# Reordering the query-preparation steps in the attention schedules of the scalar and vector engines

A Trainium2 kernel in raw Bass, reviewed for correctness before it was run.

## The reference

~~~python
import numpy as np
import jax
import jax.numpy as jnp
def _softmax(x, axis=-1):
    return jax.nn.softmax(x, axis=axis)
def _gelu(x):
    return jax.nn.gelu(x, approximate=True)
def _silu(x):
    return jax.nn.silu(x)
def _sigmoid(x):
    return jax.nn.sigmoid(x)
def _layernorm(x, axis=-1, eps=1e-05):
    m = jnp.mean(x, axis=axis, keepdims=True)
    v = jnp.var(x, axis=axis, keepdims=True)
    return (x - m) / jnp.sqrt(v + eps)
def _scatter_add(tgt, idx, src, axis=0):
    return tgt.at[idx].add(src)
def _segment_sum(src, seg, n):
    return jax.ops.segment_sum(src, seg, n)
kernel_name = 'mk_seq_preln_d1_jaxref_r8_d210f3'
def setup_inputs(seed: int=0):
    np.random.seed(seed)
    _w = jnp.asarray
    def _L0_attn_setup():
        import jax, jax.numpy as jnp
        import numpy as np
        B, S, HID = (2, 256, 256)
        NH, DN, DR, DV, RANK = (16, 128, 64, 128, 64)
        DQK = DN + DR
        SCALE = DQK ** (-0.5)
        EPS = 1e-05
        def _rope(x, theta):
            x1, x2 = (x[..., 0::2], x[..., 1::2])
            c, s = (jnp.cos(theta), jnp.sin(theta))
            return jnp.stack([x1 * c - x2 * s, x1 * s + x2 * c], axis=-1).reshape(x.shape)
        def _layernorm(x, gamma, beta):
            mu = jnp.mean(x, axis=-1, keepdims=True)
            var = jnp.var(x, axis=-1, keepdims=True)
            return (x - mu) * jax.lax.rsqrt(var + EPS) * gamma + beta
        key = jax.random.key(seed)
        ks = jax.random.split(key, 8)
        def xavier(k, fan_in, fan_out, gain=1.0):
            lim = gain * np.sqrt(6.0 / (fan_in + fan_out))
            return jax.random.uniform(k, (fan_in, fan_out), jnp.float32, -lim, lim)
        return {'hidden_states': jax.random.normal(ks[0], (B, S, HID), jnp.float32), 'freqs_cis': jax.random.uniform(ks[1], (S, DR // 2), jnp.float32) * 2.0 * np.pi, 'Wq': xavier(ks[2], HID, NH * DQK), 'Wkv_a': xavier(ks[3], HID, RANK + DR), 'kv_gamma': jnp.ones((RANK,), jnp.float32), 'kv_beta': jnp.zeros((RANK,), jnp.float32), 'Wkv_b': xavier(ks[4], RANK, NH * (DN + DV)), 'Wout': xavier(ks[5], NH * DV, HID, gain=1.0 / np.sqrt(2.0))}
    _L0_attn_in = _L0_attn_setup()
    def _L0_ffn_setup():
        import jax, jax.numpy as jnp
        import numpy as np
        B, S, D = (4, 64, 256)
        E, K, H = (8, 2, 176)
        HS = 2 * 176
        ALPHA = 0.001
        W_SCALE = 0.02
        def _moe_forward(hidden_states, gate_w, w_gate, w_up, w_down, sw_gate, sw_up, sw_down):
            b, s, d = hidden_states.shape
            x = hidden_states.reshape(-1, d)
            T = x.shape[0]
            logits = x @ gate_w
            scores = jax.nn.softmax(logits, axis=-1)
            topk_w, topk_idx = jax.lax.top_k(scores, K)
            mask = jax.nn.one_hot(topk_idx, E, dtype=scores.dtype).sum(axis=1)
            ce = mask.mean(axis=0)
            Pi = scores.mean(axis=0)
            aux_loss = (Pi * ce * E).sum() * ALPHA
            comb = jnp.zeros((T, E), dtype=x.dtype)
            comb = comb.at[jnp.arange(T)[:, None], topk_idx].add(topk_w)
            g = jax.nn.silu(jnp.einsum('td,edh->teh', x, w_gate)) * jnp.einsum('td,edh->teh', x, w_up)
            routed = jnp.einsum('teh,ehd,te->td', g, w_down, comb)
            shared = jax.nn.silu(x @ sw_gate) * (x @ sw_up) @ sw_down
            out = (routed + shared).reshape(b, s, d)
            return (out, aux_loss)
        key = jax.random.key(seed)
        ks = jax.random.split(key, 8)
        rn = lambda k, sh: jax.random.normal(k, sh, dtype=jnp.float32)
        return {'hidden_states': rn(ks[0], (B, S, D)), 'gate_w': rn(ks[1], (D, E)) * W_SCALE, 'w_gate': rn(ks[2], (E, D, H)) * W_SCALE, 'w_up': rn(ks[3], (E, D, H)) * W_SCALE, 'w_down': rn(ks[4], (E, H, D)) * W_SCALE, 'sw_gate': rn(ks[5], (D, HS)) * W_SCALE, 'sw_up': rn(ks[6], (D, HS)) * W_SCALE, 'sw_down': rn(ks[7], (HS, D)) * W_SCALE}
    _L0_ffn_in = _L0_ffn_setup()
    _d = {'L0_attn_hidden_states': _L0_attn_in['hidden_states'], 'L0_attn_freqs_cis': _L0_attn_in['freqs_cis'], 'L0_attn_Wq': _L0_attn_in['Wq'], 'L0_attn_Wkv_a': _L0_attn_in['Wkv_a'], 'L0_attn_kv_gamma': _L0_attn_in['kv_gamma'], 'L0_attn_kv_beta': _L0_attn_in['kv_beta'], 'L0_attn_Wkv_b': _L0_attn_in['Wkv_b'], 'L0_attn_Wout': _L0_attn_in['Wout'], 'L0_ffn_gate_w': _L0_ffn_in['gate_w'], 'L0_ffn_w_gate': _L0_ffn_in['w_gate'], 'L0_ffn_w_up': _L0_ffn_in['w_up'], 'L0_ffn_w_down': _L0_ffn_in['w_down'], 'L0_ffn_sw_gate': _L0_ffn_in['sw_gate'], 'L0_ffn_sw_up': _L0_ffn_in['sw_up'], 'L0_ffn_sw_down': _L0_ffn_in['sw_down']}
    _x0 = _d['L0_attn_hidden_states']
    _d['L0_attn_hidden_states'] = jax.random.normal(jax.random.fold_in(jax.random.key(seed), 1), (8, 256, 256), dtype=_x0.dtype)
    del _x0
    return _d
def reference(L0_attn_hidden_states, L0_attn_freqs_cis, L0_attn_Wq, L0_attn_Wkv_a, L0_attn_kv_gamma, L0_attn_kv_beta, L0_attn_Wkv_b, L0_attn_Wout, L0_ffn_gate_w, L0_ffn_w_gate, L0_ffn_w_up, L0_ffn_w_down, L0_ffn_sw_gate, L0_ffn_sw_up, L0_ffn_sw_down):
    def _L0_attn_ref(hidden_states, freqs_cis, Wq, Wkv_a, kv_gamma, kv_beta, Wkv_b, Wout):
        import jax, jax.numpy as jnp
        import numpy as np
        B, S, HID = (2, 256, 256)
        NH, DN, DR, DV, RANK = (16, 128, 64, 128, 64)
        DQK = DN + DR
        SCALE = DQK ** (-0.5)
        EPS = 1e-05
        def _rope(x, theta):
            x1, x2 = (x[..., 0::2], x[..., 1::2])
            c, s = (jnp.cos(theta), jnp.sin(theta))
            return jnp.stack([x1 * c - x2 * s, x1 * s + x2 * c], axis=-1).reshape(x.shape)
        def _layernorm(x, gamma, beta):
            mu = jnp.mean(x, axis=-1, keepdims=True)
            var = jnp.var(x, axis=-1, keepdims=True)
            return (x - mu) * jax.lax.rsqrt(var + EPS) * gamma + beta
        b, s, _ = hidden_states.shape
        max_len = freqs_cis.shape[0]
        pos = jnp.arange(s) % max_len
        theta = freqs_cis[pos]
        q = (hidden_states @ Wq).reshape(b, s, NH, DQK)
        q_nope, q_rope = (q[..., :DN], q[..., DN:])
        q_rope = _rope(q_rope, theta[None, :, None, :])
        kv = hidden_states @ Wkv_a
        kv_c, k_rope = (kv[..., :RANK], kv[..., RANK:])
        k_rope = _rope(k_rope, theta[None, :, :])
        kv_c = _layernorm(kv_c, kv_gamma, kv_beta)
        kvb = (kv_c @ Wkv_b).reshape(b, s, NH, DN + DV)
        k_nope, v = (kvb[..., :DN], kvb[..., DN:])
        k = jnp.concatenate([k_nope, jnp.broadcast_to(k_rope[:, :, None, :], (b, s, NH, DR))], axis=-1)
        q = jnp.concatenate([q_nope, q_rope], axis=-1)
        scores = jnp.einsum('bthd,bshd->btsh', q, k) * SCALE
        weights = jax.nn.softmax(scores.astype(jnp.float32), axis=2).astype(q.dtype)
        attn = jnp.einsum('btsh,bshd->bthd', weights, v).reshape(b, s, NH * DV)
        return attn @ Wout
    def _L0_ffn_ref(hidden_states, gate_w, w_gate, w_up, w_down, sw_gate, sw_up, sw_down):
        import jax, jax.numpy as jnp
        import numpy as np
        B, S, D = (4, 64, 256)
        E, K, H = (8, 2, 176)
        HS = 2 * 176
        ALPHA = 0.001
        W_SCALE = 0.02
        def _moe_forward(hidden_states, gate_w, w_gate, w_up, w_down, sw_gate, sw_up, sw_down):
            b, s, d = hidden_states.shape
            x = hidden_states.reshape(-1, d)
            T = x.shape[0]
            logits = x @ gate_w
            scores = jax.nn.softmax(logits, axis=-1)
            topk_w, topk_idx = jax.lax.top_k(scores, K)
            mask = jax.nn.one_hot(topk_idx, E, dtype=scores.dtype).sum(axis=1)
            ce = mask.mean(axis=0)
            Pi = scores.mean(axis=0)
            aux_loss = (Pi * ce * E).sum() * ALPHA
            comb = jnp.zeros((T, E), dtype=x.dtype)
            comb = comb.at[jnp.arange(T)[:, None], topk_idx].add(topk_w)
            g = jax.nn.silu(jnp.einsum('td,edh->teh', x, w_gate)) * jnp.einsum('td,edh->teh', x, w_up)
            routed = jnp.einsum('teh,ehd,te->td', g, w_down, comb)
            shared = jax.nn.silu(x @ sw_gate) * (x @ sw_up) @ sw_down
            out = (routed + shared).reshape(b, s, d)
            return (out, aux_loss)
        out, _aux = _moe_forward(hidden_states, gate_w, w_gate, w_up, w_down, sw_gate, sw_up, sw_down)
        return out
    x = L0_attn_hidden_states
    x = x + _L0_attn_ref(_layernorm(x, axis=-1), L0_attn_freqs_cis, L0_attn_Wq, L0_attn_Wkv_a, L0_attn_kv_gamma, L0_attn_kv_beta, L0_attn_Wkv_b, L0_attn_Wout)
    x = x + _L0_ffn_ref(_layernorm(x, axis=-1), L0_ffn_gate_w, L0_ffn_w_gate, L0_ffn_w_up, L0_ffn_w_down, L0_ffn_sw_gate, L0_ffn_sw_up, L0_ffn_sw_down)
    return x
_drawn_inputs = setup_inputs
def setup_inputs(seed=0):
    import zlib
    import numpy as np
    out = dict(_drawn_inputs(seed))
    spreads = {'L0_attn_kv_gamma': (1.0, 0.6), 'L0_attn_kv_beta': (0.0, 0.415)}
    factors = {'L0_attn_freqs_cis': 8.0,
     'L0_attn_Wq': 8.0,
     'L0_attn_Wkv_a': 4.793,
     'L0_ffn_gate_w': 8.0,
     'L0_ffn_w_gate': 8.0,
     'L0_ffn_w_up': 8.0,
     'L0_ffn_w_down': 8.0,
     'L0_ffn_sw_gate': 2.881,
     'L0_ffn_sw_up': 2.851,
     'L0_ffn_sw_down': 2.845}
    for name, (base, spread) in spreads.items():
        noise = np.random.default_rng([zlib.crc32(name.encode()), seed]).standard_normal(out[name].shape)
        drawn = base * np.exp(spread * noise) if base else spread * noise
        out[name] = jnp.asarray(drawn.astype(out[name].dtype))
    for name, factor in factors.items():
        out[name] = (out[name] * factor).astype(out[name].dtype)
    return out
~~~

## The kernel before

This version passed the check below.

Parts that the change does not touch are left out, as marked.

~~~python
from contextlib import ExitStack
import concourse.bass as bass
from concourse import mybir
F32 = mybir.dt.float32
F32R = mybir.dt.float32r
ALU = mybir.AluOpType
ACT = mybir.ActivationFunctionType
AX = mybir.AxisListType
P = 128
B, S, D = 8, 256, 256
NT = S // P
KD = D // P
NH, DN, DR, DV, RANK = 16, 128, 64, 128, 64
DQK = DN + DR
NP = NH // 2
HR = DR // 2
E, H = 8, 176
EH = E * H
HS = 2 * H
ER = EH // P
ES = -(-HS // P)
CH = ES + ER
LO = 32
CK = LO + E
TOP = 2
SCALE = float(DQK) ** -0.5
EPS = 1e-5
STAGE = 6
WO = 4
TW = 2 * P + 3 * RANK
# ... lines 31 to 42 left out
class AllEvents:
    def __init__(self, nc, ctx):
        def count(name, per_round, head=0):
            return Events(ctx.enter_context(nc.semaphore(name)), per_round, head)
# ... lines 47 to 109 left out
        self.latent_zero = ctx.enter_context(nc.semaphore("latent_zero"))
        self.ones_set = ctx.enter_context(nc.semaphore("ones_set"))
class Layer:
    def __init__(self, nc, ctx):
        def sb(name, shape, dt=F32):
            return ctx.enter_context(nc.sbuf_tensor(name, shape, dt))
        def bank(name):
            return ctx.enter_context(nc.psum_tensor(name, [P, 2, S], F32))
# ... lines 118 to 142 left out
def weights(nc, L, d):
    with ExitStack() as ctx:
        def sb(name, shape, dt=F32):
            return ctx.enter_context(nc.sbuf_tensor(name, shape, dt))
        def sem(name):
            return ctx.enter_context(nc.semaphore(name))
# ... lines 149 to 361 left out
def loop(nc, L, d):
    ev = L.events
    with ExitStack() as ctx:
        def sb(name, shape, dt=F32):
            return ctx.enter_context(nc.sbuf_tensor(name, shape, dt))
# ... lines 367 to 469 left out
                else:
                    pe.wait_ge(ev.exp_done.sem, ev.exp_done.upto(i, h - 1))
                for j in range(NT):
                    last = three(L.ps_s[h % 2][:, j, :],
                                 [(q_hi[p % 2][:, n, tile(j)], q_lo[p % 2][:, n, tile(j)], kT_hi[:, :], kT_lo[:, :])])
                last.then_inc(ev.s_full.sem, 1)
            def turn(i, h):
                pe.wait_ge(ev.pn_done.sem, ev.pn_done.upto(i, h + 1))
                if h == 0:
                    pe.wait_ge(ev.klo_done.sem, ev.klo_done.upto(i, 1))
                elif h == 1:
                    pe.wait_ge(ev.kn_done.sem, ev.kn_done.upto(i, 1))
                else:
                    pe.wait_ge(ev.plo_done.sem, ev.plo_done.upto(i, h - 1))
                for c in range(NT):
                    for j in range(NT):
                        last = nc.tensor.transpose(L.ps_t[h % 2][:, c, tile(j)], probs[h % 3][:, j, tile(c)], L.ident[:, :])
                last.then_inc(ev.t_full.sem, 1)
            def attend(i, h):
                p, n = divmod(h, 2)
                pe.wait_ge(ev.plo_done.sem, ev.plo_done.upto(i, h + 1))
                if n == 0:
                    pe.wait_ge(ev.olo_done.sem, ev.olo_done.upto(i, p))
                if h == 0:
                    pe.wait_ge(ev.kvlo_done.sem, ev.kvlo_done.upto(i, 1))
                twice = "p n c -> p (n c)"
                last = three(L.ps_o[:, n, :],
                             [(kv_hi[:, c, :, :].rearrange(twice), kv_lo[:, c, :, :].rearrange(twice),
                               pT_hi[h % 3][:, c, :], pT_lo[h % 3][:, c, :]) for c in range(NT)])
                last.then_inc(ev.pv_done.sem, 1)
            def project(i, p):
                pe.wait_ge(ev.olo_done.sem, ev.olo_done.upto(i, p + 1))
                if p == 0:
                    pe.wait_ge(ev.osb_done.sem, ev.osb_done.before(i, 1))
                for j in range(NT):
                    last = three(L.ps_y[:, j, :], [(o_hi[p % 2][:, tile(j)], o_lo[p % 2][:, tile(j)], L.wo_hi[:, p, :], L.wo_lo[:, p, :])],
                                 start=p == 0 and j == 0, stop=p == NP - 1, skip=True)
                last.then_inc(ev.out_done.sem, 1)
            def attention(i):
                pe.wait_ge(ev.xalo_done.sem, ev.xalo_done.upto(i, 1))
                query(i, 0)
                query(i, 1)
                for p in range(NP + 4):
                    if p < NP:
                        scores(i, 2 * p)
                    if 3 <= p < NP + 3:
                        project(i, p - 3)
                    if 1 <= p < NP + 1:
                        turn(i, 2 * p - 2)
                    if 2 <= p < NP + 2:
                        attend(i, 2 * p - 4)
                        attend(i, 2 * p - 3)
                    if p < NP:
                        scores(i, 2 * p + 1)
                    if p + 2 < NP:
                        query(i, p + 2)
                    if 1 <= p < NP + 1:
                        turn(i, 2 * p - 1)
            def gate_up(i, m):
                if m < 2:
                    pe.wait_ge(ev.qcos_done.sem, ev.qcos_done.upto(i, NP - 1 + m))
                else:
                    pe.wait_ge(ev.su_done.sem, ev.su_done.upto(i, m - 1))
                rows = chunk_rows(m)
                for n in range(2):
                    if m < ES:
                        cols = slice(m * P, m * P + rows)
                        w = [(L.sgu_hi[:, n * KD + k, cols], L.sgu_lo[:, n * KD + k, cols]) for k in range(KD)]
                    else:
                        hi, lo = ((L.mg_hi, L.mg_lo), (L.mu_hi, L.mu_lo))[n]
                        w = [(hi[:, k, tile(m - ES)], lo[:, k, tile(m - ES)]) for k in range(KD)]
                    last = three(L.ps_q[m % 2][0:rows, n, :],
                                 [(*w[k], xf_hi[:, k, :], xf_lo[:, k, :]) for k in range(KD)])
                last.then_inc(ev.gu_full.sem, 1)
            def spread(i, m):
                c = m - ES
                if c == 0:
                    pe.wait_ge(ev.combhi_done.sem, ev.combhi_done.upto(i, 1))
                if c >= 2:
                    pe.wait_ge(ev.cb_done.sem, ev.cb_done.upto(i, c - 1))
                nc.tensor.matmul(L.ps_s[c % 2][:, 0, :], L.sel[:, tile(c)], cT[:, :], start=True, stop=True
                                 ).then_inc(ev.cb_full.sem, 1)
            def down(i, m):
                pe.wait_ge(ev.ulo_done.sem, ev.ulo_done.upto(i, m + 1))
                if m == 0:
                    pe.wait_ge(ev.x2_done.sem, ev.x2_done.upto(i, 1))
                rows = chunk_rows(m)
                hi, lo, c = (L.sd_hi, L.sd_lo, m) if m < ES else (L.md_hi, L.md_lo, m - ES)
                for j in range(NT):
                    last = three(L.ps_y[:, j, :], [(u_hi[m % 3][0:rows, tile(j)], u_lo[m % 3][0:rows, tile(j)],
                                                    hi[0:rows, c, :], lo[0:rows, c, :])],
                                 start=m == 0 and j == 0, stop=m == CH - 1, skip=True)
                last.then_inc(ev.down_done.sem, 1)
            def experts(i, prep):
                pe.wait_ge(ev.xhf_done.sem, ev.xhf_done.upto(i, 1))
                pe.wait_ge(ev.plo_done.sem, ev.plo_done.upto(i, NH))
                for k in range(KD):
                    for j in range(NT):
                        last = nc.tensor.transpose(L.ps_t[0][:, k, tile(j)], xhat[:, j, tile(k)], L.ident[:, :])
                last.then_inc(ev.xf_turned.sem, 1)
                pe.wait_ge(ev.xfhi_done.sem, ev.xfhi_done.upto(i, 1))
                pe.wait_ge(ev.xflo_done.sem, ev.xflo_done.upto(i, 1))
                pe.wait_ge(ev.exp_done.sem, ev.exp_done.upto(i, NH))
                for j in range(NT):
                    last = three(L.ps_s[0][:, 0, j * E:(j + 1) * E],
                                 [(xf_hi[:, k, tile(j)], xf_lo[:, k, tile(j)], L.gw_hi[:, k, :], L.gw_lo[:, k, :]) for k in range(KD)])
                last.then_inc(ev.logits_full.sem, 1)
                for m in range(CH + 2):
                    if m < CH:
                        gate_up(i, m)
                    if m == ES - 1:
                        pe.wait_ge(ev.comb_done.sem, ev.comb_done.upto(i, 1))
                        for j in range(NT):
                            last = nc.tensor.transpose(L.ps_s[1][:, 0, tile(j)], comb2[:, j, :], L.ident[:, :])
                        last.then_inc(ev.comb_turned.sem, 1)
                    if ES <= m < CH:
                        spread(i, m)
                    if m >= 2:
                        down(i, m - 2)
                    if prep:
                        if m == 4:
                            prep_turn(i + 1)
                        if m == 6:
                            prep_kv(i + 1)
                        if m == 11:
                            prep_k(i + 1)
            prep_turn(0)
            prep_kv(0)
            prep_k(0)
            with pe.Fori(0, B - 1) as i:
                attention(i)
                experts(i, True)
            attention(B - 1)
            experts(B - 1, False)
        @block.scalar
        def _(act):
            copy = lambda out, src: nc.scalar.activation(out, src, ACT.Copy)
            def prep_x(r):
                act.wait_ge(ev.xa_turned.sem, ev.xa_turned.upto(r, 1))
                copy(xa_hi[:, :, :], L.ps_t[0][:, :, :]).then_inc(ev.xahi_done.sem, 1)
            def prep_k(r):
                act.wait_ge(ev.k_turned.sem, ev.k_turned.upto(r, 1))
                copy(kT_hi[:, :], L.ps_t[0][:, 0, :]).then_inc(ev.khi_done.sem, 1)
            def swap(i, p):
                act.wait_ge(ev.q_full.sem, ev.q_full.upto(i, p + 1))
                if p >= 1:
                    act.wait_ge(ev.qrot_done.sem, ev.qrot_done.upto(i, p))
                copy(qswap[even, :, :], L.ps_q[p % 2][odd, :, :])
                copy(qswap[odd, :, :], L.ps_q[p % 2][even, :, :]).then_inc(ev.swap_done.sem, 1)
            def query_hi(i, p):
                act.wait_ge(ev.qrot_done.sem, ev.qrot_done.upto(i, p + 1))
                if p >= 2:
                    act.wait_ge(ev.s_full.sem, ev.s_full.upto(i, 2 * p - 2))
                copy(q_hi[p % 2][:, :, :], qf[:, :, :]).then_inc(ev.qhi_done.sem, 1)
            def exps(i, h):
                act.wait_ge(ev.max_done.sem, ev.max_done.upto(i, h + 1))
                if h >= 3:
                    act.wait_ge(ev.t_full.sem, ev.t_full.upto(i, h - 2))
                for j in range(NT):
                    last = nc.scalar.activation(probs[h % 3][:, j, :], L.ps_s[h % 2][:, j, :], ACT.Exp,
                                                bias=nmax[:, h, j:j + 1], accum_out=rsum[:, h, j:j + 1])
                last.then_inc(ev.exp_done.sem, 1)
            def probs_hi(i, h):
                act.wait_ge(ev.t_full.sem, ev.t_full.upto(i, h + 1))
                if h >= 3:
                    act.wait_ge(ev.pv_done.sem, ev.pv_done.upto(i, h - 2))
                copy(pT_hi[h % 3][:, :, :], L.ps_t[h % 2][:, :, :]).then_inc(ev.phi_done.sem, 1)
            def attended_hi(i, p):
                act.wait_ge(ev.pv_done.sem, ev.pv_done.upto(i, 2 * p + 2))
                if p >= 2:
                    act.wait_ge(ev.out_done.sem, ev.out_done.upto(i, p - 1))
                for n in range(2):
                    last = copy(o_hi[p % 2][half[n], :], L.ps_o[half[n], n, :])
                last.then_inc(ev.ohi_done.sem, 1)
            def attention(i):
                swap(i, 0)
                query_hi(i, 0)
                swap(i, 1)
                for p in range(NP + 3):
                    if 2 <= p < NP + 2:
                        probs_hi(i, 2 * p - 3)
                    if p < NP:
                        exps(i, 2 * p)
                    if 1 <= p < NP + 1:
                        probs_hi(i, 2 * p - 2)
                    if 2 <= p < NP + 2:
                        attended_hi(i, p - 2)
                    if p + 1 < NP:
                        query_hi(i, p + 1)
                    if p < NP:
                        exps(i, 2 * p + 1)
                    if p + 2 < NP:
                        swap(i, p + 2)
            def experts(i, prep):
                act.wait_ge(ev.xf_turned.sem, ev.xf_turned.upto(i, 1))
                copy(xf_hi[:, :, :], L.ps_t[0][:, :, :]).then_inc(ev.xfhi_done.sem, 1)
                act.wait_ge(ev.lmax_done.sem, ev.lmax_done.upto(i, 1))
                for j in range(NT):
                    last = nc.scalar.activation(eprob[:, j, :], L.ps_s[0][:, 0, j * E:(j + 1) * E], ACT.Exp,
                                                bias=lmax[:, j:j + 1], accum_out=esum[:, j:j + 1])
                last.then_inc(ev.gate_exp_done.sem, 1)
                for m in range(CH):
                    act.wait_ge(ev.gu_full.sem, ev.gu_full.upto(i, m + 1))
                    if m >= 2:
                        act.wait_ge(ev.su_done.sem, ev.su_done.upto(i, m - 1))
                    rows = chunk_rows(m)
                    nc.scalar.activation(gate[m % 2][0:rows, :], L.ps_q[m % 2][0:rows, 0, :], ACT.Silu).then_inc(ev.silu_done.sem, 1)
                    if m == ES - 1:
                        act.wait_ge(ev.comb_turned.sem, ev.comb_turned.upto(i, 1))
                        copy(cT[:, :], L.ps_s[1][0:CK, 0, :]).then_inc(ev.combhi_done.sem, 1)
                    if prep:
                        if m == 4:
                            prep_x(i + 1)
                        if m == 11:
                            prep_k(i + 1)
            prep_x(0)
            prep_k(0)
            with act.Fori(0, B - 1) as i:
                attention(i)
                experts(i, True)
            attention(B - 1)
            experts(B - 1, False)
        @block.vector
        def _(dve):
            vec = nc.vector
            def minus_hi(lo, src, hi):
                return vec.tensor_tensor(lo, src, hi.bitcast(F32), ALU.subtract)
            class Steps:
                def __init__(self, events, i):
                    self.events, self.i, self.n = events, i, 0
                def __call__(self, ins, carry=False):
                    self.n += 1
                    ins.then_inc(self.events.sem, 1)
                    dve.wait_ge(self.events.sem, self.events.upto(self.i, self.n))
                    if carry:
                        vec.memset(carrier[:, :], 0.0)
                def end(self):
                    assert self.n == self.events.per_round
            def moments(step, src, mean, var, done):
                for j in range(NT):
                    last = vec.bn_stats(bn[:, j, :], src(j))
                step(last, carry=True)
                for j in range(NT):
                    last = vec.bn_aggr(mean[:, j, :], bn[:, j, :])
                step(last)
                vec.tensor_scalar(var[:, :], mean[:, :, 1], EPS, None, ALU.add).then_inc(done.sem, 1)
            def normalise(out, src, mean, rstd, done):
                for j in range(NT):
                    last = vec.tensor_scalar(out(j), src(j), mean[:, j, 0:1], rstd[:, j:j + 1], ALU.subtract, ALU.mult)
                last.then_inc(done.sem, 1)
            def kv_tile(j):
                return L.ps_t[1][:, 0, j * P:j * P + RANK]
            def prep_moments(r, step):
                dve.wait_ge(ev.x_loaded.sem, ev.x_loaded.upto(r, 16))
                moments(step, lambda j: xin[:, j, :], mean_a, var_a, ev.vara_done)
            def prep_normal(r):
                dve.wait_ge(ev.vara_done.sem, ev.vara_done.upto(r, 1))
                dve.wait_ge(ev.rsa_done.sem, ev.rsa_done.upto(r, 1))
                normalise(lambda j: xhat[:, j, :], lambda j: xin[:, j, :], mean_a, rstd_a, ev.xha_done)
            def prep_x(r):
                dve.wait_ge(ev.xahi_done.sem, ev.xahi_done.upto(r, 1))
                minus_hi(xa_lo[:, :, :], L.ps_t[0][:, :, :], xa_hi[:, :, :]).then_inc(ev.xalo_done.sem, 1)
            def prep_kv(r, step):
                dve.wait_ge(ev.kv_full.sem, ev.kv_full.upto(r, 1))
                moments(step, kv_tile, mean_k, var_k, ev.vark_done)
                rot = L.ps_t[1][:, 0, :].rearrange("p (j n) -> p j n", j=NT)
                evens, odds = rot[:, :, RANK::2], rot[:, :, RANK + 1::2]
                for n, (x, trig) in enumerate(((evens, L.kcos), (odds, L.ksin), (evens, L.ksin), (odds, L.kcos))):
                    last = vec.tensor_tensor(krot[:, n, :, :], x, trig[:, :, :], ALU.mult)
                last.then_inc(ev.kr_done.sem, 1)
            def prep_kn(r):
                dve.wait_ge(ev.vark_done.sem, ev.vark_done.upto(r, 1))
                dve.wait_ge(ev.rsk_done.sem, ev.rsk_done.upto(r, 1))
                normalise(lambda j: kp[:, j, 0:RANK], kv_tile, mean_k, rstd_k, ev.kn_done)
            def prep_k(r):
                dve.wait_ge(ev.khi_done.sem, ev.khi_done.upto(r, 1))
                minus_hi(kT_lo[:, :], L.ps_t[0][:, 0, :], kT_hi[:, :]).then_inc(ev.klo_done.sem, 1)
            def query_cos(i, p):
                dve.wait_ge(ev.swap_done.sem, ev.swap_done.upto(i, p + 1))
                if p >= 1:
                    dve.wait_ge(ev.qhi_done.sem, ev.qhi_done.upto(i, p))
                vec.tensor_tensor(qf[:, :, :], L.ps_q[p % 2][:, :, :], L.qcos[:, :].unsqueeze(1).to_broadcast([P, 2, S]),
                                  ALU.mult).then_inc(ev.qcos_done.sem, 1)
            def query_lo(i, p):
                dve.wait_ge(ev.qhi_done.sem, ev.qhi_done.upto(i, p + 1))
                minus_hi(q_lo[p % 2][:, :, :], qf[:, :, :], q_hi[p % 2][:, :, :]).then_inc(ev.qlo_done.sem, 1)
            def maxima(i, h):
                dve.wait_ge(ev.s_full.sem, ev.s_full.upto(i, h + 1))
                vec.tensor_reduce(nmax[:, h, :], L.ps_s[h % 2][:, :, :], AX.X, ALU.max, negate=True).then_inc(ev.max_done.sem, 1)
            def inverse(i, h):
                dve.wait_ge(ev.exp_done.sem, ev.exp_done.upto(i, h + 1))
                vec.reciprocal(rinv[:, h, :], rsum[:, h, :]).then_inc(ev.rinv_done.sem, 1)
            def probs_lo(i, h):
                dve.wait_ge(ev.phi_done.sem, ev.phi_done.upto(i, h + 1))
                minus_hi(pT_lo[h % 3][:, :, :], L.ps_t[h % 2][:, :, :], pT_hi[h % 3][:, :, :]).then_inc(ev.plo_done.sem, 1)
            def attended_lo(i, p):
                dve.wait_ge(ev.ohi_done.sem, ev.ohi_done.upto(i, p + 1))
                for n in range(2):
                    last = minus_hi(o_lo[p % 2][half[n], :], L.ps_o[half[n], n, :], o_hi[p % 2][half[n], :])
                last.then_inc(ev.olo_done.sem, 1)
            def attention(i):
                query_cos(i, 0)
                query_lo(i, 0)
                for p in range(NP + 3):
                    if p < NP:
                        maxima(i, 2 * p)
                    if p + 1 < NP:
                        query_cos(i, p + 1)
                    if 2 <= p < NP + 2:
                        probs_lo(i, 2 * p - 3)
                    if p < NP:
                        inverse(i, 2 * p)
                    if 1 <= p < NP + 1:
                        probs_lo(i, 2 * p - 2)
                    if p < NP:
                        maxima(i, 2 * p + 1)
                    if 2 <= p < NP + 2:
                        attended_lo(i, p - 2)
                    if p < NP:
                        inverse(i, 2 * p + 1)
                    if p + 1 < NP:
                        query_lo(i, p + 1)
            def experts(i, prep):
                step = Steps(ev.ffn_step, i)
                dve.wait_ge(ev.out_done.sem, ev.out_done.upto(i, NP))
                dve.wait_ge(ev.out_stored.sem, ev.out_stored.before(i, 16))
                vec.tensor_tensor(x2[:, :, :], L.ps_y[:, :, :], xin[:, :, :], ALU.add).then_inc(ev.x2_done.sem, 1)
                dve.wait_ge(ev.x2_done.sem, ev.x2_done.upto(i, 1))
                moments(step, lambda j: x2[:, j, :], mean_f, var_f, ev.varf_done)
                dve.wait_ge(ev.varf_done.sem, ev.varf_done.upto(i, 1))
                dve.wait_ge(ev.rsf_done.sem, ev.rsf_done.upto(i, 1))
                normalise(lambda j: xhat[:, j, :], lambda j: x2[:, j, :], mean_f, rstd_f, ev.xhf_done)
                dve.wait_ge(ev.xfhi_done.sem, ev.xfhi_done.upto(i, 1))
                minus_hi(xf_lo[:, :, :], L.ps_t[0][:, :, :], xf_hi[:, :, :]).then_inc(ev.xflo_done.sem, 1)
                dve.wait_ge(ev.logits_full.sem, ev.logits_full.upto(i, 1))
                vec.tensor_reduce(lmax[:, :], L.ps_s[0][:, 0, 0:NT * E].rearrange("p (j e) -> p j e", j=NT), AX.X, ALU.max,
                                  negate=True).then_inc(ev.lmax_done.sem, 1)
                dve.wait_ge(ev.gate_exp_done.sem, ev.gate_exp_done.upto(i, 1))
                step(vec.reciprocal(einv[:, :], esum[:, :]))
                for j in range(NT):
                    last = vec.tensor_scalar(score[:, j, 0:E], eprob[:, j, :], einv[:, j:j + 1], None, ALU.mult)
                step(last, carry=True)
                for j in range(NT):
                    last = vec.max(top[:, j, :], score[:, j, 0:E])
                step(last)
                step(vec.tensor_copy(top[:, :, TOP:E], L.sentinel[:, 0:E - TOP].unsqueeze(1).to_broadcast([P, NT, E - TOP])),
                     carry=True)
                for j in range(NT):
                    last = vec.match_replace(rest[:, j, :], top[:, j, :], score[:, j, :], 0.0)
                step(last)
                step(vec.tensor_tensor(comb[:, :, :], score[:, :, 0:E], rest[:, :, 0:E], ALU.subtract))
                step(vec.tensor_copy(comb2[:, :, 0:E].bitcast(F32R), comb[:, :, :]))
                vec.tensor_tensor(comb2[:, :, LO:CK], comb[:, :, :], comb2[:, :, 0:E], ALU.subtract).then_inc(ev.comb_done.sem, 1)
                step.end()
                prep_step = Steps(ev.prep_step, i + 1) if prep else None
                for m in range(CH):
                    rows = chunk_rows(m)
                    dve.wait_ge(ev.silu_done.sem, ev.silu_done.upto(i, m + 1))
                    up, act = L.ps_q[m % 2][0:rows, 1, :], gate[m % 2][0:rows, :]
                    if m >= 2:
                        dve.wait_ge(ev.ulo_done.sem, ev.ulo_done.upto(i, m - 1))
                    if m < ES:
                        vec.tensor_tensor(unit[m % 2][0:rows, :], up, act, ALU.mult).then_inc(ev.su_done.sem, 1)
                    else:
                        c = m - ES
                        vec.tensor_tensor(prod[m % 2][:, :], up, act, ALU.mult).then_inc(ev.su_done.sem, 1)
                        dve.wait_ge(ev.su_done.sem, ev.su_done.upto(i, m + 1))
                        dve.wait_ge(ev.cb_full.sem, ev.cb_full.upto(i, c + 1))
                        vec.tensor_tensor(unit[m % 2][:, :], L.ps_s[c % 2][:, 0, :], prod[m % 2][:, :], ALU.mult
                                          ).then_inc(ev.cb_done.sem, 1)
                    if prep:
                        if m == 1:
                            prep_moments(i + 1, prep_step)
                        if m == 3:
                            prep_normal(i + 1)
                        if m == 5:
                            prep_x(i + 1)
                        if m == 8:
                            prep_kv(i + 1, prep_step)
                        if m == 9:
                            prep_kn(i + 1)
                        if m == 12:
                            prep_k(i + 1)
                            prep_step.end()
                dve.wait_ge(ev.down_done.sem, ev.down_done.upto(i, CH))
                vec.tensor_tensor(x2[:, :, :], L.ps_y[:, :, :], x2[:, :, :], ALU.add).then_inc(ev.osb_done.sem, 1)
            vec.tensor_copy(score[:, :, E:2 * E], L.sentinel[:, :].unsqueeze(1).to_broadcast([P, NT, E]))
            vec.memset(comb2[:, :, :], 0.0)
            vec.memset(qswap[0:RANK, :, :], 0.0).then_inc(ev.latent_zero, 1)
            step = Steps(ev.prep_step, 0)
            prep_moments(0, step)
            prep_normal(0)
            prep_x(0)
            prep_kv(0, step)
            prep_kn(0)
            prep_k(0)
            step.end()
            with dve.Fori(0, B - 1) as i:
                attention(i)
                experts(i, True)
            attention(B - 1)
            experts(B - 1, False)
        @block.gpsimd
        def _(pool):
            gp = nc.gpsimd
            def hi_of(hi, src):
                ones = one[0:src.shape[0], 0:1]
                while ones.ndim < src.ndim:
                    ones = ones.unsqueeze(1)
                return gp.tensor_tensor(hi, src, ones.to_broadcast(list(src.shape)), ALU.mult)
            def power(var, rstd, ready, done, r):
                pool.wait_ge(ready.sem, ready.upto(r, 1))
                gp.tensor_tensor(rstd[:, :], var[:, :], L.minus_half[:, :], ALU.pow).then_inc(done.sem, 1)
            def prep_kp(r):
                pool.wait_ge(ev.kr_done.sem, ev.kr_done.upto(r, 1))
                gp.tensor_tensor(kp[:, :, RANK:RANK + HR], krot[:, 0, :, :], krot[:, 1, :, :], ALU.subtract)
                gp.tensor_tensor(kp[:, :, RANK + HR:P], krot[:, 2, :, :], krot[:, 3, :, :], ALU.add)
                pool.wait_ge(ev.kn_done.sem, ev.kn_done.upto(r, 1))
                lat = kp[:, :, 0:RANK]
                wide = lambda t: t[:, :].unsqueeze(1).to_broadcast([P, NT, RANK])
                gp.tensor_tensor(lat, lat, wide(L.gamma), ALU.mult).then_inc(ev.kp_part.sem, 1)
                pool.wait_ge(ev.kp_part.sem, ev.kp_part.upto(r, 1))
                gp.tensor_tensor(lat, lat, wide(L.beta), ALU.add).then_inc(ev.kp_done.sem, 1)
                pool.wait_ge(ev.kp_done.sem, ev.kp_done.upto(r, 1))
                for n in range(2):
                    last = hi_of(kv_hi[:, :, n, :], lat)
                last.then_inc(ev.kvhi_done.sem, 1)
                pool.wait_ge(ev.kvhi_done.sem, ev.kvhi_done.upto(r, 1))
                for n in range(2):
                    last = gp.tensor_tensor(kv_lo[:, :, n, :], lat, kv_hi[:, :, n, :].bitcast(F32), ALU.subtract)
                last.then_inc(ev.kvlo_done.sem, 1)
            def rotate(i, p):
                pool.wait_ge(ev.swap_done.sem, ev.swap_done.upto(i, p + 1))
                gp.tensor_tensor(qswap[:, :, :], qswap[:, :, :], L.qsin[:, :].unsqueeze(1).to_broadcast([P, 2, S]), ALU.mult).then_inc(ev.qrot_part.sem, 1)
                pool.wait_ge(ev.qrot_part.sem, ev.qrot_part.upto(i, p + 1))
                pool.wait_ge(ev.qcos_done.sem, ev.qcos_done.upto(i, p + 1))
                gp.tensor_tensor(qf[:, :, :], qf[:, :, :], qswap[:, :, :], ALU.add).then_inc(ev.qrot_done.sem, 1)
            def normal(i, h):
                pool.wait_ge(ev.rinv_done.sem, ev.rinv_done.upto(i, h + 1))
                gp.tensor_tensor(probs[h % 3][:, :, :], probs[h % 3][:, :, :], rinv[:, h, :].unsqueeze(2).to_broadcast([P, NT, S]),
                                 ALU.mult).then_inc(ev.pn_done.sem, 1)
            def attention(i):
                rotate(i, 0)
                for p in range(NP):
                    if p + 1 < NP:
                        rotate(i, p + 1)
                    normal(i, 2 * p)
                    normal(i, 2 * p + 1)
            def experts(i, prep):
                power(var_f, rstd_f, ev.varf_done, ev.rsf_done, i)
                for m in range(CH):
                    if m < ES:
                        pool.wait_ge(ev.su_done.sem, ev.su_done.upto(i, m + 1))
                    else:
                        pool.wait_ge(ev.cb_done.sem, ev.cb_done.upto(i, m - ES + 1))
                    if m >= 3:
                        pool.wait_ge(ev.down_done.sem, ev.down_done.upto(i, m - 2))
                    hi_of(u_hi[m % 3], unit[m % 2][:, :]).then_inc(ev.uhi_done.sem, 1)
                    pool.wait_ge(ev.uhi_done.sem, ev.uhi_done.upto(i, m + 1))
                    gp.tensor_tensor(u_lo[m % 3], unit[m % 2][:, :], u_hi[m % 3].bitcast(F32),
                                     ALU.subtract).then_inc(ev.ulo_done.sem, 1)
                    if prep:
                        if m == 1:
                            power(var_a, rstd_a, ev.vara_done, ev.rsa_done, i + 1)
                        if m == 8:
                            power(var_k, rstd_k, ev.vark_done, ev.rsk_done, i + 1)
                        if m == 9:
                            prep_kp(i + 1)
            gp.memset(one[:, :], 1.0).then_inc(ev.ones_set, 1)
            pool.wait_ge(ev.ones_set, 1)
            pool.wait_ge(ev.latent_zero, 1)
            power(var_a, rstd_a, ev.vara_done, ev.rsa_done, 0)
            power(var_k, rstd_k, ev.vark_done, ev.rsk_done, 0)
            prep_kp(0)
            with pool.Fori(0, B - 1) as i:
                attention(i)
                experts(i, True)
            attention(B - 1)
            experts(B - 1, False)
def layer(nc, d):
    with ExitStack() as ctx:
        L = Layer(nc, ctx)
        weights(nc, L, d)
        loop(nc, L, d)
_INS = {"L0_attn_hidden_states": "x", "L0_attn_freqs_cis": "freqs", "L0_attn_Wq": "Wq", "L0_attn_Wkv_a": "Wkv_a",
        "L0_attn_kv_gamma": "gamma", "L0_attn_kv_beta": "beta", "L0_attn_Wkv_b": "Wkv_b", "L0_attn_Wout": "Wout",
        "L0_ffn_gate_w": "gate_w", "L0_ffn_w_gate": "w_gate", "L0_ffn_w_up": "w_up", "L0_ffn_w_down": "w_down",
        "L0_ffn_sw_gate": "sw_gate", "L0_ffn_sw_up": "sw_up", "L0_ffn_sw_down": "sw_down"}
def kernel(**inputs):
    import numpy as np
    import concourse.bacc as bacc
    from concourse.bass_utils import run_bass_kernel_spmd
    nc = bacc.Bacc("TRN2", target_bir_lowering=False, num_devices=1)
    arrays, d = {}, {}
    for name, short in _INS.items():
        a = np.ascontiguousarray(inputs[name])
        arrays[f"{short}_dram"] = a
        d[short] = nc.dram_tensor(f"{short}_dram", a.shape, F32, kind="ExternalInput").ap()
    d["out"] = nc.dram_tensor("out_dram", (B, S, D), F32, kind="ExternalOutput").ap()
    layer(nc, d)
    r = run_bass_kernel_spmd(nc, [arrays], core_ids=[0])
    return r.results[0]["out_dram"]
~~~

## The change

The change moves the rotary-query work earlier in each attention trip, so that the next head pair's queries are ready before the tensor engine asks for them. On the scalar engine the high-part copy of the next query goes ahead of the attended-output copy. On the vector engine the cosine product opens the trip, and the low-part subtraction goes ahead of the second row-maximum. Arithmetic, buffers and semaphores stay as they were.

~~~diff
--- before.py
+++ after.py
@@ -651,12 +651,12 @@
                     if p < NP:
                         exps(i, 2 * p)
                     if 1 <= p < NP + 1:
                         probs_hi(i, 2 * p - 2)
+                    if p + 1 < NP:
+                        query_hi(i, p + 1)
                     if 2 <= p < NP + 2:
                         attended_hi(i, p - 2)
-                    if p + 1 < NP:
-                        query_hi(i, p + 1)
                     if p < NP:
                         exps(i, 2 * p + 1)
                     if p + 2 < NP:
                         swap(i, p + 2)
@@ -770,26 +770,26 @@
             def attention(i):
                 query_cos(i, 0)
                 query_lo(i, 0)
                 for p in range(NP + 3):
+                    if p + 1 < NP:
+                        query_cos(i, p + 1)
                     if p < NP:
                         maxima(i, 2 * p)
-                    if p + 1 < NP:
-                        query_cos(i, p + 1)
                     if 2 <= p < NP + 2:
                         probs_lo(i, 2 * p - 3)
                     if p < NP:
                         inverse(i, 2 * p)
                     if 1 <= p < NP + 1:
                         probs_lo(i, 2 * p - 2)
+                    if p + 1 < NP:
+                        query_lo(i, p + 1)
                     if p < NP:
                         maxima(i, 2 * p + 1)
                     if 2 <= p < NP + 2:
                         attended_lo(i, p - 2)
                     if p < NP:
                         inverse(i, 2 * p + 1)
-                    if p + 1 < NP:
-                        query_lo(i, p + 1)
             def experts(i, prep):
                 step = Steps(ev.ffn_step, i)
                 dve.wait_ge(ev.out_done.sem, ev.out_done.upto(i, NP))
                 dve.wait_ge(ev.out_stored.sem, ev.out_stored.before(i, 16))
~~~

## The check

The check is the build for the chip, then a run in the instruction-level simulator with its race detector on. The run must end, and the outputs must be finite and agree with the reference within bounds. The ways it can end:

A. it passes
B. a data race: two accesses to the same memory (SBUF, PSUM or DRAM) that nothing orders, a PSUM bank conflict among them
C. a semaphore race: a wait that different increments can meet, or an increment or clear that is not ordered with a wait and can change what the wait sees
D. deadlock or hang: instructions wait on each other for ever, whether the build finds the cycle, the simulator stops, or the run times out
E. NaN or inf turns up in an output or on the way
F. wrong values: finite, but they differ from the reference by more than the check allows
G. a read of memory that was never written or still holds another tile's data, or an access out of bounds
H. the build refuses the kernel: no space, an operand or instruction that the hardware rules do not allow, or a check of the builder such as low-precision accumulation
I. the chip stops the program with an error

## The review, before the run

Only program order inside two engines moves. No count, shape or operand changes, so the risks are a wait cycle and any ordering that the old sequence supplied by accident. The opening lines of `scores` and all of `query` are not shown. They are taken to wait on `qlo_done` and on an older `qcos_done`.

**`qf`, the single query buffer, deserves the least trust.**
- `query_cos(p)` writes it on the vector engine, and Pool's `rotate` adds into it.
- `query_hi(p)` on the scalar engine and `query_lo(p)` on the vector engine read it. `query_cos(p+1)` then overwrites it.
- The scalar read is covered by `dve.wait_ge(ev.qhi_done.sem, ev.qhi_done.upto(i, p))`. No line waits on `qlo_done` before the overwrite.
- Before the change, `maxima(i, 2p)` stood between the two. Its `s_full` wait follows scores that needed `qlo_done`, so the order was carried by semaphores.
- Inside the loop the new order still has a chain. `query_lo(p+1)` precedes `maxima(2p+1)`, whose `max_done` lets `exps(2p+1)` run, and `inverse(2p+1)` waits on that `exp_done` before `query_cos(p+2)`.
- At the head of each round, `query_lo(0)` is followed directly by `query_cos(1)`. The waits there, `swap_done` 2 and `qhi_done` 1, do not depend on `query_lo(0)`.
- This is a write after a read on one in-order engine. The Trainium skill (VectorE: DVE Perf Modes) says a following op does not start until the pipe empties, and its same-engine staleness warning concerns read after write. The values are safe. Only a detector that ignores program order for this direction would object.
- Pool's later write of `qf` waits on `qcos_done`, which the vector engine raises after `query_lo`.

**Deadlock, traced for trip p.**
- `query_cos(p+1)` needs `swap(p+1)`, the last scalar step of trip p-1. That step needs `exps(2p-1)`, whose maximum is already issued. It also needs `query(p+1)` and `qrot` of pair p, both from trip p-1.
- `query_lo(p+1)` needs `query_hi(p+1)`, which now follows `probs_hi(2p-2)`. That copy needs `turn(2p-2)`, which needs `normal(2p-2)` and `plo_done` 2p-3, both from trip p-1.
- `query_hi(p+1)` needs `rotate(p+1)`, which needs `query_cos(p+1)` (already issued) and Pool finishing `normal(2p-1)`, whose `rinv` came at the end of trip p-1. Its `s_full` threshold is 2p, met by `scores(2p-1)`.
- `maxima(2p+1)` needs `scores(2p+1)` behind `attend(2p-3)`, which needs `probs_lo(2p-3)`, earlier in the same vector trip.
- `attended_hi(p-2)` moved later, but nothing ahead of it waits on `ohi_done` or `olo_done` for that pair.
- Trips 0 and 1 and the tail trips, where the guards drop the query steps, also resolve.

**Other buffers.**
- `q_hi[(p+1)%2]`: the `s_full` wait covers both heads of pair p-1. `q_lo` inherits the same order through `qhi_done`.
- `qswap`: the scalar rewrite still waits on `qrot_done`.
- `ps_q`: `query_cos` waits on `swap_done`, so the scalar and vector reads of a bank stay apart. Feed-forward reuse waits on `qcos_done` NP-1 and NP, still eight increments per round.
- `ps_s`: `exps` follows `max_done`, and the reuse in `scores` follows `exp_done`.
- `ps_t`, `ps_o`, `o_hi`, `pT_hi`: the `plo_done`, `olo_done`, `out_done` and `pv_done` waits are untouched.

**Semaphores.** Each moved step raises its own event from the same engine, in the same order of p, the same number of times per round. Thresholds keep their meaning.

**Numerics, bounds and build.** The same instructions run on the same operands, so there is no new NaN, layout or allocation question.

Chances: A 58, B 34, C 1, D 3, E 0.5, F 1.5, G 0.5, H 1, I 0.5.

Forecast: A

## The result

The version failed with a data race.

~~~text
RaceCondition: Single-core race (core 0)
WRITE(qf) without proper synchronization with prior op READ(qf) which is DVE instruction #85, but this WRITE is only synchronized with DVE instructions through #84.
Prior Instruction I-3100 : DVE TensorTensor wait:S[qhi_done]>=R[DVE_tmp_3095] out=[dt.float32r@q_lo0_set:[[512, 128], [1, 512]]] in=[dt.float32@qf_set:[[512, 128], [1, 512]], dt.float32@q_hi0_set:[[512, 128], [1, 512]]] op=AluOpType.subtract  update:S[qlo_done]++1
Current Instruction I-3105 : DVE TensorTensor wait:S[qhi_done]>=R[DVE_tmp_3095] out=[dt.float32@qf_set:[[512, 128], [1, 512]]] in=[dt.float32@ps_q1_set:[[512, 128], [1, 512]], dt.float32@qcos_set:[[256, 128], [0, 2], [1, 256]]] op=AluOpType.mult  update:S[qcos_done]++1
~~~

## The repair

A later version passed the same check. Against the failing version:

~~~diff
--- before.py
+++ after.py
@@ -741,19 +741,19 @@
                 dve.wait_ge(ev.vark_done.sem, ev.vark_done.upto(r, 1))
                 dve.wait_ge(ev.rsk_done.sem, ev.rsk_done.upto(r, 1))
                 normalise(lambda j: kp[:, j, 0:RANK], kv_tile, mean_k, rstd_k, ev.kn_done)
             def prep_k(r):
                 dve.wait_ge(ev.khi_done.sem, ev.khi_done.upto(r, 1))
                 minus_hi(kT_lo[:, :], L.ps_t[0][:, 0, :], kT_hi[:, :]).then_inc(ev.klo_done.sem, 1)
             def query_cos(i, p):
                 dve.wait_ge(ev.swap_done.sem, ev.swap_done.upto(i, p + 1))
                 if p >= 1:
-                    dve.wait_ge(ev.qhi_done.sem, ev.qhi_done.upto(i, p))
+                    dve.wait_ge(ev.qlo_done.sem, ev.qlo_done.upto(i, p))
                 vec.tensor_tensor(qf[:, :, :], L.ps_q[p % 2][:, :, :], L.qcos[:, :].unsqueeze(1).to_broadcast([P, 2, S]),
                                   ALU.mult).then_inc(ev.qcos_done.sem, 1)
             def query_lo(i, p):
                 dve.wait_ge(ev.qhi_done.sem, ev.qhi_done.upto(i, p + 1))
                 minus_hi(q_lo[p % 2][:, :, :], qf[:, :, :], q_hi[p % 2][:, :, :]).then_inc(ev.qlo_done.sem, 1)
             def maxima(i, h):
                 dve.wait_ge(ev.s_full.sem, ev.s_full.upto(i, h + 1))
                 vec.tensor_reduce(nmax[:, h, :], L.ps_s[h % 2][:, :, :], AX.X, ALU.max, negate=True).then_inc(ev.max_done.sem, 1)
             def inverse(i, h):
~~~

## Why

**The lines at fault.** All query pairs share one buffer, `qf`. On the vector engine `query_lo(p)` reads it and `query_cos(p+1)` then overwrites it. The only guard in `query_cos` for that reuse was `dve.wait_ge(ev.qhi_done.sem, ev.qhi_done.upto(i, p))`. It covers the scalar engine's read in `query_hi`, but not the vector engine's own read in `query_lo`, which raises `qlo_done`.

**Why the old order passed.** At the head of a round the vector engine ran `query_cos(0)`, `query_lo(0)`, `maxima(i, 0)`, `query_cos(1)`. `maxima(i, 0)` waits on `s_full`, raised by `scores(i, 0)`, which reads `q_lo[0]` on the tensor engine. The opening waits of `scores` are left out, but the pass fits a wait there on `qlo_done`. So the wait in `maxima` carried the completion of `query_lo(0)` to the overwrite.

**What the change did.** It moved `query_cos(i, p + 1)` above `maxima(i, 2 * p)`. At p = 0 the vector order becomes `query_cos(0)`, `query_lo(0)`, `query_cos(1)`. The two waits of `query_cos(1)` are:
- `swap_done` at two increments, from `swap(i, 1)`, which waits on `q_full` and on one `qrot_done`;
- `qhi_done` at one increment, from `query_hi(i, 0)`, which waits on one `qrot_done`.

That `qrot_done` comes from Pool's `rotate(i, 0)`, which waited on the `qcos_done` of `query_cos(0)`. Both chains therefore reach back to `query_cos(0)` and stop one vector instruction short of `query_lo(0)`.

**Matching the message.**
- I-3100 subtracts `q_hi0` from `qf` into `q_lo0`, so it is a `query_lo` of an even pair.
- I-3105 writes `qf` from `ps_q1`, so it is a `query_cos` of an odd pair.
- Both wait on `qhi_done` against the same register, as `query_lo(0)` and `query_cos(1)` do, each asking for one increment.
- "Through #84" with the read at #85 fits `query_cos(0)` and `query_lo(0)`. Before any later even pair's `query_lo`, the preceding vector instruction is a `probs_lo`.

**Later pairs.** Between `query_lo(p+1)` and `query_cos(p+2)` stand `maxima(2p+1)` and `inverse(2p+1)`. The wait of `inverse` on `exp_done` follows `max_done`, which is raised after `query_lo(p+1)`. By the code these pairs stay ordered, if a completion on the vector engine covers that engine's earlier instructions, as the message's "through #84" suggests. Only one report is printed, so the run does not show them.

**The repair.** One line changes: `query_cos` now waits on `ev.qlo_done.sem, ev.qlo_done.upto(i, p)`. The overwrite thus waits until `query_lo(p-1)` has completed. Dropping the `qhi_done` wait loses nothing, because `query_lo(p-1)` itself waited for `qhi_done` at p increments, so the scalar read had finished first. No cycle arises, since each `query_lo(p-1)` precedes `query_cos(p)` in vector order. It is a real ordering edge, so it cures the missing order and does not merely quiet the report.

**Not involved.** The repaired version keeps every moved line and passes. The earlier `query_hi`, the later `attended_hi` and the earlier `query_lo` therefore show no fault of their own once that wait is there.

**Not settled.** Whether the values would have come out right without the wait was not run.

## On a chip

Whether more than the checker would object is open, since nothing shown measures this case. The Trainium skill (VectorE: DVE Perf Modes) describes a pipeline drain between vector operations, and the stale data that it measures between two such operations are reads after a write. It also says that an operation which is not held starts earlier, so the drain is not a stated guarantee for a write after a read.

## The review in hindsight

The review found the exact place: "`query_lo(0)` is followed directly by `query_cos(1)`. The waits there, `swap_done` 2 and `qhi_done` 1, do not depend on `query_lo(0)`." It also saw that semaphores had carried this order through `maxima`. It then chose A and left B at 34.

The step that went wrong is the weight given to "This is a write after a read on one in-order engine", which is true in itself. The next remark, "Only a detector that ignores program order for this direction would object", described the detector that did object. The forecast took as likelier, without a line to support it, that the race detector credits program order on one engine. The check asks whether anything orders the two accesses, and the review had just shown that no semaphore did.

The code gave a hint. `Steps` has the vector engine wait on its own increments after each step, and `experts` waits on `x2_done`, which the same engine has just raised. Those waits mostly guard reads after writes, but they show that the kernel does not lean on program order alone there.

The review also took the skill's statement about the pipe emptying without its qualifier that an operation which is not held starts earlier. Its deadlock trace was sound, as the repair keeps every move, waits for no less, and passes. Its chain for the later pairs agrees with the code, but the repair adds a direct wait for those pairs too and so does not test it.

## What to carry to other kernels

When instructions are reordered within one engine, list each buffer that the engine both reads and later overwrites, and ask which wait carried the old order; an unrelated instruction in between may have been the carrier. Check the head of the schedule apart from the steady state, since the first two items can become neighbours there. Here the race detector wanted a semaphore chain even for a write after a read on one in-order engine. When the overwrite is guarded only with the last reader's own completion event, check that this reader waited for the completion of every earlier reader on another engine.
